# A change to a kernel

A Trainium2 kernel in raw Bass. Each change is traced through the code before it is run; then its result is given, and at the end why.

## The inputs

From the reference program:

~~~python
kernel_name = 'mk_macaron_d4_jaxref_r8_9ecdd6'
~~~

The reference program's inputs, by name, type and shape:

~~~text
L0_attn_x: float32 [4, 512, 128]
L0_attn_wq: float32 [128, 128]
L0_attn_bq: float32 [128]
L0_attn_wu: float32 [128, 128]
L0_attn_bu: float32 [128]
L0_ffn_router_w: float32 [128, 8]
L0_ffn_w0_kernel: float32 [8, 128, 688]
L0_ffn_w1_kernel: float32 [8, 128, 688]
L0_ffn_wo_kernel: float32 [8, 688, 128]
L1_attn_attention_mask: int32 [4, 512]
L1_attn_Wk: float32 [128, 128]
L1_attn_bk: float32 [128]
L1_attn_Wka: float32 [128, 128]
L1_attn_bka: float32 [128]
L1_attn_Wv: float32 [128, 128]
L1_attn_bv: float32 [128]
L1_attn_gamma: float32 [128]
L1_attn_beta: float32 [128]
L1_ffn_w1_w: float32 [512, 128]
L1_ffn_w1_s: float32 [512]
L1_ffn_w2_w: float32 [512, 128]
L1_ffn_w2_s: float32 [512]
L1_ffn_h1_w: float32 [512, 512]
L1_ffn_h1_s: float32 [512]
L1_ffn_h2_w: float32 [512, 512]
L1_ffn_h2_s: float32 [512]
L1_ffn_w3_w: float32 [128, 512]
L1_ffn_w3_s: float32 [128]
L2_attn_Wq: float32 [128, 128]
L2_attn_bq: float32 [128]
L2_attn_Wk: float32 [128, 128]
L2_attn_bk: float32 [128]
L2_attn_Wv: float32 [128, 128]
L2_attn_bv: float32 [128]
L2_attn_Wo: float32 [128, 128]
L2_attn_bo: float32 [128]
L2_ffn_Wr: float32 [128, 8]
L2_ffn_br: float32 [8]
L2_ffn_W_up: float32 [4, 128, 341]
L2_ffn_b_up: float32 [4, 341]
L2_ffn_W_down: float32 [8, 341, 128]
L2_ffn_b_down: float32 [8, 128]
L3_attn_w_q: float32 [128, 128]
L3_attn_w_k: float32 [128, 128]
L3_attn_w_v: float32 [128, 128]
L3_attn_w_o: float32 [128, 128]
L3_ffn_Wr: float32 [128, 8]
L3_ffn_br: float32 [8]
L3_ffn_W1: float32 [8, 128, 512]
L3_ffn_b1: float32 [8, 512]
L3_ffn_W2: float32 [8, 512, 256]
L3_ffn_b2: float32 [8, 256]
L3_ffn_W3: float32 [8, 256, 128]
L3_ffn_b3: float32 [8, 128]
~~~

## The kernel

This version passes the check below. Parts that the changes do not touch are left out, as marked.

~~~python
from contextlib import ExitStack
import numpy as np
import concourse.bass as bass
from concourse import mybir
ALU = mybir.AluOpType
ACT = mybir.ActivationFunctionType
F32 = mybir.dt.float32
BF16 = mybir.dt.bfloat16
F32R = mybir.dt.float32r
I32 = mybir.dt.int32
U32 = mybir.dt.uint32
X = mybir.AxisListType.X
EPS = 1e-5
NT = 16
# ... lines 15 to 22 left out
        self.sem, self.n, self.value, self.counted = sem, 0, {}, False
    def tick(self, *key):
        self.n += 1
        self.value[key] = self.n
        return self.sem, 1
# ... lines 28 to 31 left out
    def at(self, *key):
        return self.sem, self.value[key] if self.counted else 1
    def now(self):
        return self.sem, self.n
# ... lines 36 to 38 left out
    def wait_ge(self, sem, value):
        if value and self.passed.get(sem.name, 0) < value:
            self.passed[sem.name] = value
            self.e.wait_ge(sem, value)
# ... lines 43 to 62 left out
def build(nc, ins, out):
    ctx = ExitStack()
    with ctx:
        signals = []
        def signal(name):
            signals.append(Signal(ctx.enter_context(nc.semaphore(name))))
# ... lines 69 to 71 left out
        bank = [wide[i // 2][:, i % 2 * 512:i % 2 * 512 + 512] for i in range(8)]
# ... lines 73 to 85 left out
        def take(name, n, dt=F32):
            size = -(-n * (2 if dt == BF16 else 4) // 64) * 64
            a = nc.sbuf_base
            for lo, hi in sorted(mem["used"]):
                if a < hi and a + size > lo:
                    a = hi
            assert a + size <= nc.sbuf_top, (name, n, a + size, nc.sbuf_top)
            mem["n"] += 1
            mem["used"].append((a, a + size))
            return nc.alloc_sbuf_tensor_at(f"{name}{mem['n']}", [128, n], dt, offset=a)[:, :]
# ... lines 96 to 103 left out
        def cF(name):
            a, b = CF_AT[name]
            return cf[:, a:b]
# ... lines 107 to 110 left out
        identb, tri, onesb = cB("ident"), cB("tri"), cB("ones")
        te3 = lambda z: z.rearrange("p (t e) -> p t e", e=8)
# ... lines 113 to 118 left out
        step, steppool = signal("dve_step"), signal("pool_step")
# ... lines 120 to 124 left out
        w_hi, w_set, w_lo, x_hi, x_set, x_lo = (signal(n) for n in ("w_hi", "w_set", "w_lo", "x_hi", "x_set", "x_lo"))
        mask_set, rank, slot_set, one_hot, dispatched = (signal(n) for n in ("mask_set", "rank", "slot_set", "one_hot", "dispatched"))
        up_done, gelu_set, down_done, y_done = (signal(n) for n in ("up_done", "gelu_set", "down_done", "y_done"))
        def transpose(e, o, i):
            p = i.shape[0]
            return e.transpose(o, i, ident[0:p, 0:p] if i.dtype == F32 else identb[0:p, 0:p])
# ... lines 131 to 278 left out
        def pre_l0(m):
# ... lines 280 to 283 left out
            hi, lo = XNr[1 - m % 2], XTr[1 - m % 2]
# ... lines 285 to 292 left out
        def l0_ffn(n, pre, prepare):
# ... lines 294 to 304 left out
            ex, tmp, diff, rest, q1, pos = (te3(take(s, 128)) for s in ("ex", "tmp", "diff", "rest", "q1_", "pos"))
            mx, vm = take("mx", 16), take("vm", 16)
            cnt = take("cnt", 64).rearrange("p (g e) -> p g e", e=8)
# ... lines 308 to 524 left out
            def dve(q):
                e = q.e
                t3 = lambda p: p[:, 0:128].rearrange("p (t e) -> p t e", e=8)
                def chain(a):
                    a.then_inc(*step.tick())
                    q.wait_ge(*step.now())
                def first_largest(v, mask, number, *shifted):
                    chain(e.tensor_reduce(mx, v, X, ALU.max))
                    e.tensor_tensor(diff, v, bc8(mx), ALU.subtract).then_inc(*step.tick(*shifted))
# ... lines 534 to 536 left out
                    e.tensor_tensor(mask, tmp, bc8(vm), ALU.is_equal).then_inc(*mask_set.tick(n, number))
# ... lines 538 to 547 left out
                q.wait_ge(*rank.at(n, "count"))
# ... lines 549 to 554 left out
                e.tensor_tensor(pos, q1, tmp, ALU.add).then_inc(*slot_set.tick(n))
                def one(t):
                    q.wait_ge(*slot_set.at(n))
                    q.wait_ge(*x_lo.at(n, 3))
                    e.tensor_tensor(d[t].rearrange("p (e c) -> p e c", e=8), iota[:, 1:65].unsqueeze(1).to_broadcast([128, 8, 64]),
                                    pos[:, t, :].unsqueeze(2).to_broadcast([128, 8, 64]), ALU.is_equal).then_inc(*one_hot.tick(n, t))
# ... lines 561 to 564 left out
                q.wait_ge(*w_lo.at(n, "pad"))
                e.scalar_tensor_tensor(G[:, :, 0:8], ex, 0.5, bc8(mx), ALU.mult, ALU.mult).then_inc(*gates_set.tick(n, "tokens"))
                def product(i, f):
# ... lines 568 to 570 left out
                    e.tensor_tensor(v, v, up_bank(i, f)[1] if f < 5 else up_bank(i, f)[0][64:112, :], ALU.mult).then_inc(*mul_set.tick(n, i, f))
                def low(i, f):
                    fn, r = L0T[f][1], ring(i, f)
                    q.wait_ge(*hid_hi.at(n, i, f))
                    e.tensor_tensor(hid[1][r][0:fn, :], qr[(6 * i + f) % 4][0:fn, :], hid[0][r][0:fn, :].bitcast(F32),
                                    ALU.subtract).then_inc(*hid_set.tick(n, i, f))
# ... lines 577 to 582 left out
                def weigh(k, r, p):
# ... lines 584 to 588 left out
                    e.tensor_tensor(eoq[r].rearrange("p (g n) -> p g n", g=4), p.rearrange("p (g n) -> p g n", g=4),
                                    gs[:, 4 * r:4 * r + 4, k:k + 1].to_broadcast([128, 4, 128]), ALU.mult).then_inc(*gates_set.tick(n, k, r))
                def eo_low(k, r):
                    q.wait_ge(*eo_hi.at(n, k, r))
                    e.tensor_tensor(eo[:, k, 4 * r:4 * r + 4, 1, :], eoq[r].rearrange("p (g n) -> p g n", g=4),
                                    eo[:, k, 4 * r:4 * r + 4, 0, :].bitcast(F32), ALU.subtract).then_inc(*eo_lo.tick(n, k, r))
# ... lines 595 to 630 left out
            def pool(q):
                e = q.e
                def split_in(i, k):
                    w, low = w_in[i % 3][k]
                    q.wait_ge(*w_hi.at(n, i, k))
                    e.tensor_tensor(low, w, wh[i % 2][k].bitcast(F32), ALU.subtract).then_inc(*w_lo.tick(n, i, k))
                def split_out(i):
# ... lines 638 to 640 left out
                    e.tensor_tensor(low[0:48, 640:], w[0:48, 640:], woh[i % 2][0:48, 640:].bitcast(F32),
                                    ALU.subtract).then_inc(*w_lo.tick(n, i, "out"))
# ... lines 643 to 649 left out
                e.memset(G[:, :, 8:32], 0.0).then_inc(*w_lo.tick(n, "pad"))
# ... lines 651 to 705 left out
        def pre_l1(m):
# ... lines 707 to 709 left out
            raw = {s: both[s][0] for s in size}
            W = {s: (take(s + "h", size[s], F32R), both[s][1]) for s in size}
            v4 = lambda z: z.rearrange("p (k n) -> p k n", k=4)
            def sp(q):
                e = q.e
                for s in ("w1", "w2"):
                    e.dma_start(raw[s], ins[s + "T"]).then_inc(*pre_in[m % 2].land(m))
                for s in ("h1", "h2"):
                    e.dma_start(v4(raw[s]), ins[s + "T"].rearrange("(k p) n -> p k n", p=128)).then_inc(*pre_in[m % 2].land(m))
# ... lines 719 to 722 left out
            def act(q):
                q.wait_ge(*pre_in[m % 2].at(m))
                for s in raw:
                    q.e.copy(W[s][0], raw[s]).then_inc(*w_hi.tick(m, s))
            def dve(q):
                q.wait_ge(*pre_in[m % 2].at(m))
                for s in raw:
                    q.wait_ge(*w_hi.at(m, s))
                    q.e.tensor_tensor(W[s][1], raw[s], W[s][0].bitcast(F32), ALU.subtract).then_inc(*w_set.tick(m, s))
            return Pre(sp, (v4(w3), sc, s3, W), act=act, dve=dve)
        def l1_ffn(n, pre, prepare):
# ... lines 734 to 740 left out
            tmp = take("tmp", 512)
# ... lines 742 to 794 left out
            def act(q):
                e = q.e
                def halve_x(c):
                    if c >= 2:
                        q.wait_ge(*l1_b.at(n, c - 2, 3))
                    e.copy(xx[c % 2][0], xT[:, c * 512:(c + 1) * 512]).then_inc(*x_hi.tick(n, c))
# ... lines 801 to 810 left out
                def up(c):
                    for f in range(4):
# ... lines 813 to 817 left out
                        e.copy(h[:, f * 512:(f + 1) * 512], t).then_inc(*l1_h_hi.tick(n, c, f))
                    if c + 1 < CHUNKS:
                        halve_x(c + 1)
                def h1(c):
                    for f in range(4):
# ... lines 823 to 827 left out
                        e.copy(g[:, f * 512:(f + 1) * 512], t).then_inc(*l1_g_hi.tick(n, c, f))
# ... lines 829 to 845 left out
            def dve(q):
                e = q.e
                def halve_x(c):
                    q.wait_ge(*x_hi.at(n, c))
                    e.tensor_tensor(xx[c % 2][1], xT[:, c * 512:(c + 1) * 512], xx[c % 2][0].bitcast(F32), ALU.subtract).then_inc(*x_set.tick(n, c))
                def lower(i, f, t, done):
                    s = slice(f * 512, (f + 1) * 512)
                    e.tensor_tensor(hr[i][1][:, s], t, hr[i][0][:, s].bitcast(F32), ALU.subtract).then_inc(*done)
                def up(c):
                    for f in range(4):
# ... lines 856 to 858 left out
                        e.scalar_tensor_tensor(t, bank[place["b", c, f]], sc[:, 1, f:f + 1], t, ALU.mult, ALU.mult).then_inc(*l1_q.tick(n, "b", c, f))
# ... lines 860 to 868 left out
                def down(c):
                    for j in range(4):
# ... lines 871 to 873 left out
                        e.scalar_tensor_tensor(y, bank[place["down", c, j]][:, 0:128], 0.5, s3, ALU.mult, ALU.mult).then_inc(*step.tick(n, "down", c, j))
# ... lines 875 to 905 left out
        def pre_l1_attn(m):
# ... lines 907 to 933 left out
            def turn_dve(q, c):
                q.wait_ge(*w4_turn.at(c))
                q.e.tensor_scalar(xT[:, c * 512:(c + 1) * 512], bank[place["x", c]], cols[:, 0:1], cols[:, 1:2], ALU.mult,
                                  ALU.add).then_inc(*w4_xt.tick("x", c))
            def project_pe(q, c):
                s = slice(c * 512, (c + 1) * 512)
# ... lines 940 to 948 left out
            def project_act(q, c):
                s = slice(c * 512, (c + 1) * 512)
# ... lines 951 to 960 left out
            def project_pool(q, c):
                s = slice(c * 512, (c + 1) * 512)
                q.wait_ge(*key_set.at("w", c))
                q.e.tensor_tensor(kk[:, s], kw[:, s], keys[c % 2], ALU.mult).then_inc(*kk_set.tick(c))
# ... lines 965 to 970 left out
            def dve(q):
                q.wait_ge(*pre_in[m % 2].at(m))
                q.e.tensor_scalar(cols[:, 3:4], cols[:, 3:4], 128 ** -0.5, None, ALU.mult).then_inc(*step.tick("bias"))
# ... lines 974 to 978 left out
        def l1_attn(n, pre, prepare):
# ... lines 980 to 984 left out
            ones = cF("onesrow")
# ... lines 986 to 1007 left out
            def dve(q):
                e = q.e
                def pool_keys(c):
                    s = slice(c * 512, (c + 1) * 512)
                    q.wait_ge(*key_set.at("w", c))
                    e.tensor_tensor_scan(cum[:, s], ones, kw[:, s], 0.0, ALU.mult, ALU.add).then_inc(*step.tick())
# ... lines 1014 to 1017 left out
                    e.tensor_tensor(kk[:, s], kk[:, s], cum[:, s], ALU.mult).then_inc(*step.tick())
                    q.wait_ge(*step.now())
                    e.tensor_tensor_scan(cum[:, s], ones, kk[:, s], 0.0, ALU.mult, ALU.add).then_inc(*step.tick())
                    q.wait_ge(*step.now())
                    e.tensor_tensor(pr[:, s], cum[:, s], vals[:, s], ALU.mult).then_inc(*pool_set.tick(c))
# ... lines 1023 to 1053 left out
        l2_m_hi, l2_m_lo, l2_y = (signal(n) for n in ("l2_m_hi", "l2_m_lo", "l2_y"))
        found, counted, gate_set = (signal(n) for n in ("found", "counted", "gate_set"))
        l2_add = signal("l2_add")
        def pre_l2(m):
# ... lines 1058 to 1063 left out
            hi, lo = XNr[1 - m % 2], XTr[1 - m % 2]
# ... lines 1065 to 1075 left out
            def early(q, k):
                e = q.e
                q.wait_ge(*pre_in[m % 2].at(m))
                if k == 0:
                    e.tensor_copy(wuh, wu).then_inc(*w_lo.tick(m, "up high"))
                    q.wait_ge(*w_lo.now())
                    e.tensor_tensor(wul, wu, wuh.bitcast(F32), ALU.subtract).then_inc(*w_lo.tick(m, "up"))
                else:
                    r, o = slice(0, 128 if k < 3 else 86), slice((k - 1) * 1024, k * 1024)
                    e.tensor_copy(wdh[r, o], wd[r, o]).then_inc(*w_lo.tick(m, "down high", k))
                    q.wait_ge(*w_lo.now())
                    e.tensor_tensor(wdl[r, o], wd[r, o], wdh[r, o].bitcast(F32), ALU.subtract).then_inc(*w_lo.tick(m, "down", k))
            def halve_act(q, c):
                q.wait_ge(*xt_set.at(m, c))
                q.e.copy(cut(hi, c), cut(XT[m % 2], c)).then_inc(*x_hi.tick(m, c))
            def halve_pool(q, c):
                q.wait_ge(*x_hi.at(m, c))
                q.e.tensor_tensor(cut(lo, c), cut(XT[m % 2], c), cut(hi, c).bitcast(F32), ALU.subtract).then_inc(*x_lo.tick(m, c))
            return Pre(sp, (wrb, bu, (wuh, wul), (wdh, wdl), (hi, lo)), route=wr, early=early, halve_act=halve_act, halve_pool=halve_pool)
        def l2_ffn(n, pre, prepare):
            m = n + 1
# ... lines 1097 to 1137 stand in the diff
                    o, fn = g * FM + L2T[f][0], rows(f)
                    cut = slice(i // 4 * 512, i // 4 * 512 + 512)
                    q.wait_ge(*x_lo.at(n, i // 4))
                    q.wait_ge(*w_lo.at(n, "up"))
                    if k >= 3:
                        q.wait_ge(*gelu_set.at(n, *ups[k - 3]))
                    mm3(e, bank[k % 3][0:fn, :], part(whu, slice(None), slice(o, o + fn)),
                        part(xs, slice(None), cut)).then_inc(*up_done.tick(n, i, f))
                def down(i, j):
                    p = y_bank(i, j // 2)[:, j % 2 * 256:j % 2 * 256 + 256]
                    if j % 2 == 0 and i >= 2:
                        q.wait_ge(*(l2_y.at(n, i - 2, j // 2) if i - 2 < SAVED else l2_add.at(n, i - 2, 1, j + 1)))
                    for f in range(3):
                        fn = rows(f) + (f == 2)
                        o, w = f * 512 + j * 128, f * 1024 + i % 4 * 256
                        q.wait_ge(*l2_m_lo.at(n, i, f))
                        q.wait_ge(*w_lo.at(n, "down", f + 1))
                        a = mm3(e, p, part(hl[i % 3], slice(0, fn), slice(o, o + 128)), part(whd, slice(0, fn), slice(w, w + 256)),
                                start=(f == 0), stop=(f == 2))
                    a.then_inc(*down_done.tick(n, i, j))
# ... lines 1158 to 1163 stand in the diff
                        down(i, k)
                    elif i == 13:
                        for c in range(3):
                            finish_pe(q, m, c, stage, nxt)
                finish_pe(q, m, 3, stage, nxt)
# ... lines 1169 to 1176 stand in the diff
                    if i >= 2:
                        q.wait_ge(*l2_m_lo.at(n, i - 2, f))
                    q.wait_ge(*up_done.at(n, i, f))
# ... lines 1180 to 1186 stand in the diff
                    q.wait_ge(*down_done.at(n, i, 2 * p + 1))
                    e.copy(ysb[i][:, p * 512:(p + 1) * 512], y_bank(i, p)).then_inc(*l2_y.tick(n, i, p))
                for s, i, k in order:
                    if s == "up":
                        up(i, k)
                    elif s == "down" and k % 2 == 1 and i < SAVED:
                        save(i, k // 2)
                    elif s == "end" and i == 13:
                        for c in range(3):
                            finish_act(q, m, c, stage, nxt)
                finish_act(q, m, 3, stage, nxt)
            def dve(q):
                e = q.e
                def chain(a):
                    a.then_inc(*step.tick())
                    q.wait_ge(*step.now())
                q.wait_ge(*logits.at(n))
                q.wait_ge(*pre_in[n % 2].at(n))
# ... lines 1205 to 1240 stand in the diff
                        for j in range(4):
                            t = 4 * c + j
                            y = ysb[i][:, j * 256:(j + 1) * 256] if i < SAVED else y_bank(i, j // 2)[:, j % 2 * 256:j % 2 * 256 + 256]
                            if h == 0:
                                q.wait_ge(*(l2_y.at(n, i, j // 2) if i < SAVED else down_done.at(n, i, j | 1)))
                            if h == 1 or g > 0:
                                q.wait_ge(*l2_add.at(n, i - 1 + h, 1 - h, j))
                            e.scalar_tensor_tensor(x[:, t, :], y[:, h * 128:h * 128 + 128], gate[:, t, 2 * g + h:2 * g + h + 1], x[:, t, :],
                                                   ALU.mult, ALU.add).then_inc(*l2_add.tick(n, i, h, j))
                    if g == 3:
# ... lines 1251 to 1261 stand in the diff
                    q.wait_ge(*l2_m_hi.at(n, i, f))
                    e.tensor_tensor(l[0:fn, o], mid[i % 2][0:fn, o], h[0:fn, o].bitcast(F32), ALU.subtract).then_inc(*l2_m_lo.tick(n, i, f))
                for s, i, k in order:
                    if s == "up":
                        low(i, k)
                    elif s == "end" and i in (9, 11, 13):
                        finish_pool(q, m, (i - 9) // 2, nxt)
                finish_pool(q, m, 3, nxt)
            def sp(q):
                q.wait_ge(*found.at(n, 0))
                nxt.sp(q)
# ... lines 1273 to 1282 left out
        pr_mm, pr_q, pr_k, pr_v, pr_eq, pr_ek, pr_bias = (signal("lin_" + n) for n in ("mm", "q", "k", "v", "eq", "ek", "bias"))
# ... lines 1284 to 1297 left out
        def l2_attn(n, pre, prepare):
# ... lines 1299 to 1301 left out
            q_, tq, o, k_, tk, v = (take(s, 2048) for s in ("lq", "tq", "lo", "lk", "tk", "lv"))
            kv = take("kv", 512)
            nxt = prepare(m)
            bc4 = lambda z: z.unsqueeze(1).to_broadcast([128, 4, 128])
            r4 = lambda z: z.rearrange("p (t n) -> p t n", t=4)
            sl = lambda c: slice(c * 512, (c + 1) * 512)
            tl = lambda c, j: slice(c * 512 + j * 128, c * 512 + (j + 1) * 128)
# ... lines 1309 to 1360 left out
            def act(q):
# ... lines 1362 to 1368 left out
                for c in range(CHUNKS):
# ... lines 1370 to 1372 left out
                    e.copy(o[:, sl(c)], bank[place["read", c]]).then_inc(*lin_o.tick(c))
# ... lines 1374 to 1376 left out
            def dve(q):
                e = q.e
                def project(c):
# ... lines 1380 to 1387 left out
                    e.tensor_tensor(r4(k_[:, s]), r4(p), bc4(bkb), ALU.add).then_inc(*pr_k.tick(c))
# ... lines 1389 to 1392 left out
                    e.tensor_tensor(r4(v[:, s]), r4(p), bc4(bvb), ALU.add).then_inc(*pr_v.tick(c))
# ... lines 1394 to 1396 left out
                def outer(c):
                    q.wait_ge(*lin_outer.at(c))
                    e.tensor_tensor(kv[:, c * 128:(c + 1) * 128], bank[place["outer", c]][:, 0:128], cF("blockdiag"), ALU.mult).then_inc(*lin_kv.tick(c))
                def add(c):
# ... lines 1401 to 1403 left out
                    e.tensor_tensor(xc, xc, r4(bank[place["out", c]]), ALU.add).then_inc(*xsum.tick(m, c))
# ... lines 1405 to 1459 left out
        def l3_ffn(n, pre, prepare):
# ... lines 1461 to 1467 left out
            tmp, mask, mh, wi, cmp8 = (te3(take(s, 128)) for s in ("tmp", "mask", "mh", "wi", "cmp"))
            mx, vm, te, slf, here = (take(s, 16) for s in ("mx", "vm", "te", "slf", "here"))
            mb = take("mb", 128, BF16)
            tot, ahead = take("tot", 128), take("ahead", 128)
# ... lines 1472 to 1482 left out
            et = lambda z: z.rearrange("p (e t) -> p e t", e=8)
# ... lines 1484 to 1499 left out
            def pe(q):
# ... lines 1501 to 1503 left out
                e.matmul(bank[2][:, 0:128], onesb, mb, start=True, stop=True).then_inc(*rank.tick(n))
# ... lines 1505 to 1554 left out
            def act(q):
# ... lines 1556 to 1558 left out
                e.copy(xh[0], xn[:, :, :].rearrange("p t n -> p (t n)")).then_inc(*x_hi.tick(n))
                def fetch(i):
# ... lines 1561 to 1563 left out
                    e.copy(xr[i % 2][0], place["fetch", i, 0][:, 0:256]).then_inc(*x_hi.tick(n, i))
                    q.wait_ge(*ex_load[i % 4].at(n, i))
                    e.copy(wh[i % 2][0][0], wb[i % 4][0]).then_inc(*w_hi.tick(n, i, 1))
                    if i >= 2:
                        q.wait_ge(*down_done.at(n, i - 2, 1))
                    e.copy(wh[i % 2][1][0], wb[i % 4][1].rearrange("p k n -> p (k n)")).then_inc(*w_hi.tick(n, i, 2))
# ... lines 1570 to 1592 left out
            def dve(q):
                e = q.e
                def chain(a):
                    a.then_inc(*step.tick())
                    q.wait_ge(*step.now())
# ... lines 1598 to 1604 left out
                chain(e.tensor_tensor_scan(ahead, cF("scanreset"), tot, 0.0, ALU.mult, ALU.add))
# ... lines 1606 to 1608 left out
                chain(e.tensor_tensor_scan(cum, cF("onesrow")[:, 0:8], n8, 0.0, ALU.mult, ALU.add))
                chain(e.tensor_tensor(cmp8, cum.unsqueeze(1).to_broadcast([128, NT, 8]), te3(cF("i16")), ALU.is_le))
                chain(e.tensor_reduce(te, cmp8, X, ALU.add))
                e.tensor_scalar(te.bitcast(I32), te, 7.0, None, ALU.min).then_inc(*l3_te.tick(n))
# ... lines 1613 to 1620 left out
                def fetch(i):
                    if i < EARLY:
# ... lines 1623 to 1626 left out
                        for t in range(NT):
                            e.tensor_scalar(hot[i][:, t * 256:(t + 1) * 256], iota[:, 0:256], here[:, t:t + 1], None,
                                            ALU.is_equal).then_inc(*one_hot.tick(n, i, t))
                    q.wait_ge(*x_hi.at(n, i))
                    e.tensor_tensor(xr[i % 2][1], place["fetch", i, 0][:, 0:256], xr[i % 2][0].bitcast(F32),
                                    ALU.subtract).then_inc(*x_set.tick(n, i, 0))
                    q.wait_ge(*w_hi.at(n, i, 1))
                    e.tensor_tensor(wh[i % 2][0][1], wb[i % 4][0], wh[i % 2][0][0].bitcast(F32), ALU.subtract).then_inc(*w_set.tick(n, i, 1))
                    q.wait_ge(*w_hi.at(n, i, 2))
                    e.tensor_tensor(wh[i % 2][1][1], wb[i % 4][1].rearrange("p k n -> p (k n)"), wh[i % 2][1][0].bitcast(F32),
                                    ALU.subtract).then_inc(*w_set.tick(n, i, 2))
                def up(i):
                    for f in range(4):
# ... lines 1640 to 1645 left out
                        e.tensor_tensor(hr[i % 2][1][:, s], v, hr[i % 2][0][:, s].bitcast(F32), ALU.subtract).then_inc(*l3_h.tick(n, i, f))
                def last(i):
# ... lines 1648 to 1651 left out
                    e.tensor_tensor(yr[i % 2], place["last", i, 0][:, 0:256].rearrange("p (h n) -> p h n", h=2),
                                    wb[i % 4][4].unsqueeze(1).to_broadcast([128, 2, 128]), ALU.add).then_inc(*l3_y.tick(n, i, 0))
# ... lines 1654 to 1666 left out
            def pool(q):
                e = q.e
                q.wait_ge(*x_hi.at(n))
                e.tensor_tensor(xh[1], xn[:, :, :].rearrange("p t n -> p (t n)"), xh[0].bitcast(F32), ALU.subtract).then_inc(*x_lo.tick(n))
# ... lines 1671 to 1686 left out
            def sp(q):
                e = q.e
                def load_w(i):
# ... lines 1690 to 1695 left out
                    one = lambda name: ins[name][ex]
                    done = ex_load[i % 4]
                    e.dma_start(u, one("L3_ffn_W1").rearrange("a p n -> (a p) n")).then_inc(*done.land(n, i))
                    e.dma_start(v, one("L3_ffn_W2").rearrange("a (k p) n -> (a p) k n", p=128)).then_inc(*done.land(n, i))
                    e.dma_start(w, one("L3_ffn_W3").rearrange("a (k p) n -> (a p) k n", p=128)).then_inc(*done.land(n, i))
                    e.dma_start(bc, one("b12c").rearrange("a p n -> (a p) n")).then_inc(*done.land(n, i))
                    e.dma_start(b3, one("L3_ffn_b3").to_broadcast([128, 128])).then_inc(*done.land(n, i))
# ... lines 1703 to 1741 left out
        def pre_attention(kind, m):
# ... lines 1743 to 1761 left out
            def act(q):
# ... lines 1763 to 1765 left out
                q.e.copy(parts[1], rem).then_inc(*qk_second.tick(m, 0))
                q.wait_ge(*qk_rest.at(m, 0))
                q.e.copy(parts[2], rem).then_inc(*qk_third.tick(m, 0))
            def dve(q):
# ... lines 1770 to 1773 left out
                e.tensor_tensor(rem, full, parts[0], ALU.subtract).then_inc(*qk_rem.tick(m, 0))
                q.wait_ge(*qk_second.at(m, 0))
                e.tensor_tensor(rem, rem, parts[1], ALU.subtract).then_inc(*qk_rest.tick(m, 0))
# ... lines 1777 to 1781 left out
        def attention(kind, n, pre, prepare):
# ... lines 1783 to 1814 left out
            order = []
            def ahead(i):
# ... lines 1817 to 1889 left out
            def pe(q):
# ... lines 1891 to 1943 left out
                def stage_o(t, k):
# ... lines 1945 to 1947 left out
                    for b in range(4):
# ... lines 1949 to 1952 left out
                        else:
                            q.wait_ge(*ve_set.at(n, NT - 1))
# ... lines 1955 to 1959 left out
                def turn(c, p):
# ... lines 1961 to 1972 left out
                if kind == 3:
                    for t in range(NT):
                        project_v(t)
                    q.wait_ge(*ve_set.at(n, NT - 1))
# ... lines 1977 to 2010 left out
            def act(q):
                e = q.e
                def project(i, k):
                    rem, parts, full = sbuf[i % n_buf]
                    if k == 0:
# ... lines 2016 to 2019 left out
                        else:
                            if i >= n_buf:
                                q.wait_ge(*scr_in[i - n_buf].at(n))
                            e.copy(parts[0], bank[place_p["proj", i]]).then_inc(*qk_high.tick(n, i))
                    elif k == 2:
                        q.wait_ge(*qk_rem.at(n, i))
                        e.copy(parts[1], rem).then_inc(*qk_second.tick(n, i))
                    elif k == 4:
                        q.wait_ge(*qk_rest.at(n, i))
                        e.copy(parts[2], rem).then_inc(*qk_third.tick(n, i))
                def put(t, b):
# ... lines 2031 to 2034 left out
                    e.copy(queries(pieces[(t // 4) % 2][0][96:K], t, b), i_).then_inc(*at_mrow.tick(n, t, b))
                def values(t):
# ... lines 2037 to 2039 left out
                    e.copy(vq[t % 2], bank[7]).then_inc(*at_v.tick(n, t))
# ... lines 2041 to 2050 left out
                def turn(c, p):
# ... lines 2052 to 2054 left out
                    e.copy(otr[c % 2], p).then_inc(*at_oT.tick(n, c))
                for i, k in proj:
                    project(i, k)
                if kind == 3:
                    q.wait_ge(*ve_one.at(n))
                    for t in range(NT):
                        q.wait_ge(*ve_mm.at(n, t))
                        e.copy(ve[:, t, :, 0:8], bank[place_p["v", t]][:, 0:128].rearrange("p (h d) -> p h d", h=16)).then_inc(*ve_set.tick(n, t))
# ... lines 2063 to 2083 left out
            def dve(q):
                e = q.e
                def project(i, k):
# ... lines 2087 to 2090 left out
                    elif k == 1:
                        q.wait_ge(*(qk_first if kind == 0 else qk_high).at(n, i))
                        e.tensor_tensor(rem, full if kind == 0 else bank[place_p["proj", i]], parts[0], ALU.subtract).then_inc(*qk_rem.tick(n, i))
                    elif k == 3:
                        q.wait_ge(*qk_second.at(n, i))
                        e.tensor_tensor(rem, rem, parts[1], ALU.subtract).then_inc(*qk_rest.tick(n, i))
                def order_keys(i, lo, hi, key):
                    q.wait_ge(*rows_in.at(n))
                    q.wait_ge(*(k_first.at(n) if (i, lo) == (0, 0) else k_src.at(n, i)))
                    if i >= 2:
                        q.wait_ge(*at_b.at(n, 4 * i - 5, 7, 1))
                    e.tensor_copy(pieces[i % 2][1][0:96, :].rearrange("p (g c t) -> p g c t", g=16, c=16)[:, 4 * lo:4 * hi, :, :],
                                  src[0:96, :].rearrange("p (c g t) -> p g c t", g=16, c=16)[:, 4 * lo:4 * hi, :, :]).then_inc(*k_set.tick(n, i, key))
# ... lines 2104 to 2112 left out
                def split(t):
# ... lines 2114 to 2119 left out
                    e.tensor_scalar(p0, v(mxa[t % 3]), -1.0, None, ALU.mult).then_inc(*step.tick())
                    q.wait_ge(*step.now())
                    e.scalar_tensor_tensor(v(mneg), v(mxa[t % 3]), -1.0, p0, ALU.mult, ALU.subtract).then_inc(*step.tick())
# ... lines 2123 to 2125 left out
                    e.tensor_tensor(p2, v(mneg), p1, ALU.subtract).then_inc(*at_split.tick(n, t))
# ... lines 2127 to 2165 left out
            def pool(q):
                e = q.e
                def close(t):
                    dst = osb[:, t, :].rearrange("p (c d) -> p c d", d=8) if kind == 0 else osb[:, :, t * 8:t * 8 + 8]
                    q.wait_ge(*at_rc.at(n, t))
                    e.tensor_tensor(dst, ot[t % 2].rearrange("p (c m) -> p c m", m=32)[:, :, 0:8],
                                    rcs[t % 2].unsqueeze(2).to_broadcast([128, 16, 8]), ALU.mult).then_inc(*at_norm.tick(n, t))
                def add_bias(c):
                    xc = x[:, 4 * c:4 * c + 4, :]
                    q.wait_ge(*pre_in[n % 2].at(n))
                    e.tensor_tensor(xc, xc, bub.unsqueeze(1).to_broadcast([128, 4, 128]), ALU.add).then_inc(*at_bias.tick(n, c))
# ... lines 2177 to 2193 left out
            def sp(q):
                e = q.e
                def load_run(i, o, side, p0, p1, lo, hi, done, key):
# ... lines 2197 to 2201 left out
                    else:
                        o, v = o[:, lo:hi, :], v[:, 4 * i + lo:4 * i + hi, :]
# ... lines 2204 to 2206 left out
                def load_queries(i, lo, hi):
                    if i >= 2:
                        q.wait_ge(*at_b.at(n, 4 * i - 5, 7, 1))
                    done = q_first if (i, lo) == (0, 0) else q_load[i % 2]
                    for r in (0, 24, 48):
                        load_run(i, pieces[i % 2][0][r:r + 24, :], 0, 0, 3, lo, hi, done, () if done is q_first else (i,))
                def load_keys(i, lo, hi):
                    if kind == 0:
                        if i >= 1:
                            q.wait_ge(*k_set.at(n, i - 1, 1 if i == 1 else 3))
                        dst, done = src, k_first if (i, lo) == (0, 0) else k_src
                    else:
                        if i >= 2:
                            q.wait_ge(*at_b.at(n, 4 * i - 5, 7, 1))
                        dst, done = pieces[i % 2][1], k_first if (i, lo) == (0, 0) else k_load[i % 2]
                    for j, p0, p1 in ((0, 0, 3), (1, 1, 3), (1, 0, 1), (2, 2, 3), (2, 0, 2)):
                        r = 24 * j + 8 * ((p0 - j) % 3)
                        load_run(i, dst[r:r + 8 * (p1 - p0), :], len(ws) - 1, p0, p1, lo, hi, done, () if done is k_first else (i,))
# ... lines 2225 to 2232 left out
                if kind == 0:
                    e.dma_start(src[72:96, :].bitcast(F32), rows[0:24]).then_inc(*rows_in.land(n))
                    for lo, hi in parts0:
                        load_keys(0, lo, hi)
                        load_queries(0, lo, hi)
# ... lines 2238 to 2243 left out
                else:
                    for lo, hi in parts0:
                        load_queries(0, lo, hi)
                        load_keys(0, lo, hi)
# ... lines 2248 to 2250 left out
                for s, i, u in order:
# ... lines 2252 to 2286 left out
        for n in range(LAST):
            mem["used"] = list(held[n])
            s, nxt = made[n][1](n, nxt, prepare)
            stages.append((s, nxt))
# ... lines 2291 to 2353 left out
        for s in signals:
            s.n, s.counted = 0, True
        block = ctx.enter_context(nc.Block())
        @block.sync
        def _(e):
            sp_program(Queue(e))
        @block.gpsimd
        def _(e):
            pool_program(Queue(e))
        @block.scalar
        def _(e):
            act_program(Queue(e))
        @block.vector
        def _(e):
            dve_program(Queue(e))
        @block.tensor
        def _(e):
            pe_program(Queue(e))
def constants():
    f, b = {}, {}
    r = np.arange(128)
    f["ident"] = np.eye(128)
# ... lines 2376 to 2383 stand in the diff
    f["i16"] = np.tile(np.repeat(np.arange(16), 8), (128, 1))
    f["blockdiag"] = (r[:, None] // 8 == r[None, :] // 8)
    b["ident"] = np.eye(128)
    b["tri"] = r[:, None] < r[None, :]
    b["ones"] = np.ones((128, 128))
    s = np.zeros((128, 32))
    for part in range(3):
        for d in range(8):
            s[part * 8 + d, d] = 1
    s[96, 8] = 1
    b["sel"] = s
    def pack(d):
        at, o = {}, 0
# ... lines 2397 to 2399 left out
        return np.concatenate([np.asarray(v, np.float32) for v in d.values()], 1).astype(np.float32), at
    return pack(f), pack(b)
def key_rows(blocks):
    z = np.zeros((24 + 3 * blocks, 8192), np.uint16)
    for part in range(3):
        for kb in range(blocks):
            z[24 + part * blocks + kb, (np.arange(8192) % 512) // (512 // blocks) == kb] = 0x3F80
    return z.view(np.float32)
# ... lines 2408 to 2419 left out
def kernel(**inputs):
# ... lines 2421 to 2423 left out
    arrays = {n: np.ascontiguousarray(inputs[n]) for n in _INS}
    for n, src in _TRANSPOSED.items():
        arrays[n] = np.ascontiguousarray(np.transpose(inputs[src]))
    for n in ("w1_s", "w2_s", "h1_s", "h2_s"):
        arrays[n] = np.ascontiguousarray(np.reshape(inputs["L1_ffn_" + n], (4, 128)).T)
    bup = np.zeros((128, 4, 3), np.float32)
    for f, (f0, fn) in enumerate(L2T):
        bup[0:fn, :, f] = np.transpose(inputs["L2_ffn_b_up"][:, f0:f0 + fn])
    arrays["bup"] = bup
    arrays["b12c"] = np.ascontiguousarray(np.concatenate(
        [np.transpose(np.reshape(inputs["L3_ffn_" + n], (8, -1, 128)), (0, 2, 1)) for n in ("b1", "b2")], 2))
    arrays["key_rows0"], arrays["key_rows3"] = key_rows(1), key_rows(4)
    arrays["const_f"], arrays["const_b"] = CONST_F, CONST_B
    ins = {n: nc.dram_tensor(f"in_{n}", a.shape, mybir.dt.from_np(a.dtype), kind="ExternalInput").ap()
           for n, a in arrays.items()}
    ins["scratch"] = nc.dram_tensor("scratch", (2, 16, 24, 2048), BF16, kind="Internal").ap()
    ins["sorted_x"] = nc.dram_tensor("sorted_x", (3840, 128), F32, kind="Internal").ap()
    ins["sorted_y"] = nc.dram_tensor("sorted_y", (3840, 128), F32, kind="Internal").ap()
# ... lines 2442 to 2445 left out
~~~

## The check

Each version is built for the chip and then run in the instruction-level simulator with its race detector on. The run must end, and the outputs must be finite and agree with the reference within bounds. A version can fail by a data race, a semaphore race, a deadlock, NaN or inf, wrong values, a read of memory that it has not written, or a refusal by the build. The simulator fills memory that was never written with NaN and refuses most reads of bytes that still belong to an earlier tile. The race detector takes semaphore waits and drains, with what follows from them, as order. Queue order serves between TensorE's matmuls and transposes, except in the row-tile case below; on another engine it does not order a compute instruction's write after an earlier compute instruction's read, whatever the distance. It also counts as data races, when nothing orders them, two engines on one PSUM bank and 32-partition quadrant, reads included; two matmuls from different row tiles of one tiling mode into one bank and quadrant; and two Pool instructions in which different Q7 cores both read or both write the same 16 partitions, the cores being counted from each operand's start partition. A wait on an engine's compute instruction covers its earlier compute instructions. Most reads of SBUF or PSUM bytes last written under another tensor's name are refused, padding included.

## Change 1, to the kernel above

~~~diff
--- before.py
+++ after.py
@@ -1097,41 +1097,46 @@
             SAVED = 11
             wrb, bu, whu, whd, xs = pre.buf
             raw, tmp, gate = (te3(take(s, 128)) for s in ("raw", "tmp", "gate"))
-            mx, cnt, need = take("mx", 16), take("cnt", 24), take("need", 8)
-            cmpb = take("cmp", 384, BF16)
+            mx, cnt, need = take("mx", 16), take("cnt", 4), take("need", 1)
+            rawT, gtT, eqT, pref = (take(s, 128) for s in ("rawT", "gtT", "eqT", "pref"))
+            junk = [take("junk", 128, BF16) for _ in range(3)]
             mid = [take("mid", 3 * 512) for _ in range(2)]
             hl = [fine("mid", 3 * 512) for _ in range(3)]
             ysb = [take("ysb", 1024) for _ in range(SAVED)]
-            sel = [take("sel", 32).rearrange("p (j e) -> p j e", e=8) for _ in range(2)]
-            cand = take("cand", 24).rearrange("p (j e) -> p j e", e=8)
-            tot, ahead = take("tot", 128), take("ahead", 128)
+            sel, cand = [take("sel", 4) for _ in range(2)], take("cand", 3)
             nxt = prepare(m)
-            cmp_t = lambda o: cmpb[:, o:o + 128].rearrange("p (t e) -> p t e", e=8)
-            b8 = lambda z: z.unsqueeze(1).to_broadcast([128, NT, 8])
             bits = list(range(28, -1, -2))
             rows = lambda f: 128 if f < 2 else 85
             ups = [(i, f) for i in range(16) for f in range(3)]
             up_at = {u: k for k, u in enumerate(ups)}
-            order, counts, since = [("up", *u) for u in ups[0:6]], 0, 9.0
+            order = [("up", 0, 0), ("turn", 0, 0), ("up", 0, 1), ("up", 0, 2), ("count", 0, 0), ("up", 1, 0), ("up", 1, 1), ("up", 1, 2)]
+            asked = [("count", s, 0) for s in range(1, 16)] + [("back", 0, 0)]
+            since = 9.0
             for i in range(16):
                 for j in range(4):
                     for item, size in [(("down", i, j), 1.25)] + ([(("up", i + 2, j), 0.7)] if i + 2 < 16 and j < 3 else []):
-                        if since > 2.6 and counts < 16:
-                            order.append(("count", counts, 0))
-                            counts, since = counts + 1, 0.0
+                        if since > 2.2 and asked:
+                            order.append(asked.pop(0))
+                            since = 0.0
                         order.append(item)
                         since += size
                 order.append(("end", i, 0))
             y_bank = lambda i, p: bank[4 + (2 * i + p) % 4]
             def pe(q):
                 e = q.e
+                def turn_probabilities():
+                    q.wait_ge(*found.at(n, "raw"))
+                    transpose(e, bank[3][:, 0:128], raw.rearrange("p t e -> p (t e)")).then_inc(*counted.tick(n, "raw"))
+                def turn_gates():
+                    q.wait_ge(*gate_set.at(n))
+                    transpose(e, bank[3][:, 0:128], pref).then_inc(*counted.tick(n, "gates"))
                 def count(s):
                     q.wait_ge(*found.at(n, s))
                     if s < 15:
-                        a = e.matmul(bank[3][:, 0:384], onesb, cmpb[:, 0:384], start=True, stop=True)
+                        a = e.matmul(bank[3][:, 0:3], cF("same"), cnt[:, 0:3], start=True, stop=True)
                     else:
-                        e.matmul(bank[3][:, 0:256], onesb, cmpb[:, 0:256], start=True, stop=True)
-                        a = e.matmul(bank[3][:, 256:384], tri, cmpb[:, 128:256], start=True, stop=True)
+                        e.matmul(bank[3][:, 0:1], cF("same"), cnt[:, 0:1], start=True, stop=False)
+                        a = e.matmul(bank[3][:, 0:1], cF("earlier"), cnt[:, 1:2], start=False, stop=True)
                     a.then_inc(*counted.tick(n, s))
                 def up(i, f):
                     g, k = i % 4, up_at[i, f]
@@ -1158,6 +1163,10 @@
                 for s, i, k in order:
                     if s == "count":
                         count(i)
+                    elif s == "turn":
+                        turn_probabilities()
+                    elif s == "back":
+                        turn_gates()
                     elif s == "up":
                         up(i, k)
                     elif s == "down":
@@ -1169,8 +1178,6 @@
             def act(q):
                 e = q.e
                 router_act(q, n, tmp)
-                for h, l in hl:
-                    e.copy(h[64:128, 1024:1536], cF("onesrow")[64:128, :]).then_inc(*l2_m_hi.tick(n, "ones"))
                 def up(i, f):
                     fn, o = rows(f), slice(f * 512, (f + 1) * 512)
                     z = mid[i % 2][0:fn, o]
@@ -1180,7 +1187,7 @@
                     e.activation(z, bank[up_at[i, f] % 3][0:fn, :], ACT.Silu, bias=bu[0:fn, i % 4, f:f + 1]).then_inc(*gelu_set.tick(n, i, f))
                     if i >= 3:
                         q.wait_ge(*down_done.at(n, i - 3, 3))
-                    q.wait_ge(*l2_m_hi.at(n, "ones"))
+                    q.wait_ge(*w_lo.at(n, "ones"))
                     q.wait_ge(*gelu_set.now())
                     e.copy(hl[i % 3][0][0:fn, o], z).then_inc(*l2_m_hi.tick(n, i, f))
                 def save(i, p):
@@ -1205,36 +1212,32 @@
                 lg = te3(lg_sb[:, :])
                 chain(e.tensor_tensor(tmp, lg, wrb.unsqueeze(1).to_broadcast([128, NT, 8]), ALU.add))
                 router_dve(q, n, tmp, raw, tmp, mx)
-                chain(e.memset(sel[0][:, 3, :], 0.0))
-                r4 = raw.unsqueeze(1).to_broadcast([128, 3, NT, 8])
+                e.memset(sel[0][:, 3:4], 0.0).then_inc(*found.tick(n, "raw"))
+                q.wait_ge(*counted.at(n, "raw"))
+                chain(e.tensor_copy(rawT, bank[3][:, 0:128]))
                 for s, bit in enumerate(bits):
-                    now, lo = sel[s % 2], sel[s % 2][:, 3, :]
+                    now, lo = sel[s % 2], sel[s % 2][:, 3:4]
                     for j in range(3):
-                        a = e.tensor_scalar(cand[:, j, :].bitcast(I32), lo.bitcast(I32), (j + 1) << bit, None, ALU.bitwise_or)
+                        a = e.tensor_scalar(cand[:, j:j + 1].bitcast(I32), lo.bitcast(I32), (j + 1) << bit, None, ALU.bitwise_or)
                     chain(a)
-                    e.tensor_tensor(cmpb.rearrange("p (j t e) -> p j t e", j=3, e=8), r4, cand.unsqueeze(2).to_broadcast([128, 3, NT, 8]),
-                                    ALU.is_ge).then_inc(*found.tick(n, s))
+                    for j in range(3):
+                        a = e.tensor_scalar(junk[j], rawT, cand[:, j:j + 1], 0.0, ALU.is_ge, ALU.add, accum_out=cnt[:, j:j + 1])
+                    a.then_inc(*found.tick(n, s))
                     q.wait_ge(*counted.at(n, s))
-                    chain(e.tensor_reduce(cnt.rearrange("p (j e) -> p j e", e=8),
-                                          bank[3][:, 0:384].rearrange("p (j t e) -> p j e t", j=3, e=8), X, ALU.add))
-                    chain(e.scalar_tensor_tensor(now[:, 0:3, :], cnt.rearrange("p (j e) -> p j e", e=8), 256.0, cand, ALU.is_ge, ALU.mult))
-                    chain(e.tensor_reduce(sel[1 - s % 2][:, 3, :], now.rearrange("p j e -> p e j"), X, ALU.max))
-                lo = sel[1][:, 3, :]
-                gt, eq = cmp_t(0), cmp_t(128)
-                e.tensor_tensor(gt, raw, b8(lo), ALU.is_gt)
-                e.tensor_tensor(eq, raw, b8(lo), ALU.is_equal).then_inc(*found.tick(n, 15))
+                    chain(e.scalar_tensor_tensor(now[:, 0:3], bank[3][:, 0:3], 256.0, cand, ALU.is_ge, ALU.mult))
+                    chain(e.tensor_reduce(sel[1 - s % 2][:, 3:4], now, X, ALU.max))
+                lo = sel[1][:, 3:4]
+                e.tensor_scalar(gtT, rawT, lo, 0.0, ALU.is_gt, ALU.add, accum_out=cnt[:, 0:1])
+                e.tensor_scalar(eqT, rawT, lo, 0.0, ALU.is_equal, ALU.add, accum_out=cnt[:, 1:2]).then_inc(*found.tick(n, 15))
+                q.wait_ge(*found.now())
+                e.tensor_tensor_scan(pref, cF("onesrow")[:, 0:128], eqT, 0.0, ALU.mult, ALU.add)
                 q.wait_ge(*counted.at(n, 15))
-                et = lambda z: z.rearrange("p (e t) -> p e t", e=8)
-                chain(e.tensor_copy(et(tot), bank[3][:, 128:256].rearrange("p (t e) -> p e t", e=8)))
-                chain(e.tensor_reduce(cnt[:, 0:8], bank[3][:, 0:128].rearrange("p (t e) -> p e t", e=8), X, ALU.add))
-                e.tensor_scalar(need, cnt[:, 0:8], -1.0, 256.0, ALU.mult, ALU.add)
-                chain(e.tensor_tensor_scan(ahead, cF("scanreset"), tot, 0.0, ALU.mult, ALU.add))
-                chain(e.tensor_tensor(ahead, ahead, tot, ALU.subtract))
-                chain(e.tensor_tensor(tmp, te3(bank[3][:, 256:384]), ahead.rearrange("p (e t) -> p t e", e=8), ALU.add))
-                chain(e.tensor_tensor(tmp, tmp, b8(need), ALU.is_lt))
-                chain(e.tensor_tensor(tmp, tmp, eq, ALU.mult))
-                chain(e.tensor_tensor(tmp, gt, tmp, ALU.add))
-                chain(e.scalar_tensor_tensor(gate, tmp, 0.5, raw, ALU.mult, ALU.mult))
+                chain(e.tensor_scalar(need, bank[3][:, 0:1], -1.0, 256.0, ALU.mult, ALU.add))
+                chain(e.scalar_tensor_tensor(eqT, pref, need, eqT, ALU.is_le, ALU.mult))
+                chain(e.tensor_tensor(gtT, gtT, eqT, ALU.add))
+                e.scalar_tensor_tensor(pref, gtT, 0.5, rawT, ALU.mult, ALU.mult).then_inc(*gate_set.tick(n))
+                q.wait_ge(*counted.at(n, "gates"))
+                chain(e.tensor_copy(gate, te3(bank[3][:, 0:128])))
                 for i in range(16):
                     c, g = i // 4, i % 4
                     for h in range(2):
@@ -1251,11 +1254,10 @@
                         finish_dve(q, m, c, nxt, ready=l2_add.at(n, i, 1, 3))
             def pool(q):
                 e = q.e
-                for k in range(3):
-                    q.wait_ge(*l2_m_hi.at(n, "ones"))
-                    o = slice(1024, 1536)
-                    e.tensor_tensor(hl[k][1][64:128, o], cF("onesrow")[64:128, :], cF("onesrow")[64:128, :], ALU.subtract).then_inc(*steppool.tick())
-                q.wait_ge(*steppool.now())
+                for h, l in hl:
+                    one = cF("onesrow")[64:128, :]
+                    e.tensor_tensor(l[64:128, 1024:1536], one, one, ALU.subtract)
+                    e.tensor_copy(h[64:128, 1024:1536], one).then_inc(*w_lo.tick(n, "ones"))
                 def low(i, f):
                     fn, o = rows(f), slice(f * 512, (f + 1) * 512)
                     h, l = hl[i % 3]
@@ -2376,8 +2378,8 @@
     f["iota"] = np.tile(np.arange(512), (128, 1))
     f["mhalf"] = np.full((128, 16), -0.5)
     f["ridx"] = np.tile(8 - np.arange(8), (128, 16))
-    g, e = np.arange(16)[:, None] // 2, np.arange(8)[None, :]
-    f["coff"] = np.tile(((e // 2) * 128 + ((e % 2) ^ (g % 2)) * 64 + 1).reshape(1, 128), (128, 1))
+    f["same"] = (r[:, None] % 8 == r[None, :] % 8)
+    f["earlier"] = f["same"] & (r[:, None] < r[None, :])
     f["onesrow"] = np.ones((128, 512))
     f["scanreset"] = np.tile((np.arange(128) % 16 != 0), (128, 1))
     f["k256"] = np.tile(256 * np.arange(8), (128, 8))
~~~

### Trace

1. Hunks in order.
- Buffers: `cnt` shrinks to 4 columns and `need` to 1. `rawT, gtT, eqT, pref` (128 fp32 each) and three bf16 `junk` are new. `sel` and `cand` become 4 and 3 columns. `cmp`, `tot` and `ahead` go.
- `order`: "turn" follows up(0,0), count 0 follows up(0,2), and counts 1..15 plus "back" are placed at `since > 2.2`.
- pe: two fp32 transposes into bank[3], and counts through `cF("same")` and `cF("earlier")`.
- act: the ones copies into `h` go, and the wait moves to `w_lo.at(n, "ones")`.
- dve: the search runs on [128,1] columns with `accum_out`, and `gate` comes back by a transpose.
- pool: the ones of `h` and the zeros of `l` are written at once, with the `l2_m_hi` wait and the `steppool.now()` wait both removed.
- constants: `coff` goes, `same` and `earlier` come.

2. Layout. `raw` is [token p, (t e)], so the transpose gives row r = 8t+e, column p. `same[k,m]` is k%8 == m%8, so out[m,j] sums `cnt[k,j]` over the 16 rows of one expert, which is the count over 2048 tokens. Each partial is at most 128, an exact integer. The columns are fp32 [128,3] against a stationary fp32 [128,128], which is legal.

3. Does the search lose `lo` when no candidate qualifies? At s=0, `now` is sel[0] and its column 3 was memset to 0. `now[:, 0:3]` takes the kept candidates, and the max reads all four columns of `now`, column 3 included. s=1 uses sel[1], and s=14 (bit 0) writes sel[1] column 3. `lo = sel[1][:, 3:4]` agrees, with 15 steps in all.

4. Ties. At s=15, column 0 first gets the expert's total of gt with start=True, then the eq counts of rows k<m of the same expert. `need` = 256 − gt − earlier eq. `pref` is the inclusive scan of eqT. `pref is_le need` times eqT keeps the first ones in token order 128t+p. The factor 0.5 and `rawT` follow, and the second transpose returns [p,(t e)] to `te3(bank[3])`. The values are right. Both matmuls go to the same bank and quadrants in queue order, and the second has start=False where the bits are set.

5. DVE ordering. The three accumulating instructions write different `junk` and different `cnt` columns. The last increments `found`, and PE's wait covers the earlier two. DVE waits on counted(s), so rewriting `cnt` at s+1 follows PE's read. `cand` is rewritten only after the chained scalar_tensor_tensor. The scan into `pref` has no increment, but the chained `need` instruction comes later on the same engine and its wait covers it. `eqT` is read by the scan after `found.now()`. The memset of sel[0] carries `found "raw"`, and counted "raw" returns through PE. The accumulator outputs are fp32, only the discarded `junk` is bf16, and `need` reads a single PSUM input.

6. Bank 3. `up` uses 0..2 and y_bank 4..7. The rawT copy is chained before found 0, so PE's count 0 follows it. `need` is chained before gate_set, so the gates transpose follows that read. The gate copy is chained before any l2_add, so later users that follow the adds are after it.

7. Deadlock? One i adds 4×1.25 + 3×0.7 = 7.1. Emission comes after 2.2 to 3.2 units, so the 16 asked items end around i=6. The first down needing an add is i=13 (i−2 = 11 = SAVED). "back" is long past, and the 11 earlier groups need only `l2_y`. ACT and Pool ignore "turn" and "back". No cycle forms.

8. ACT side. `w_lo.tick(n, "ones")` is called three times with one key, so the stored value is the third. ACT waits for all three before writing h[0:85, 1024:1536] over rows 64..84. Pool's `low(i, 2)` writes l[0:85], overlapping the zeros in rows 64..84. It waits on l2_m_hi(n,i,f), raised after ACT's `w_lo` wait, so it is ordered through ACT. Row 85 of `h` and `l` reaches PE through l2_m_lo, which covers earlier Pool work. The removed `steppool` wait is thus replaced.

9. Pool's entry to the stage. Question: do the new writes into `hl` hit previous-stage scratch still in use? Pool's previous work closes with the halving of chunk 3, `q.wait_ge(*x_hi.at(m, c))`. That follows the final x, hence the previous stage's compute, as far as the printed lines show. The exact call order in l2_attn's pool is left out.

10. Same place, Q7 cores. The new first instruction is `e.tensor_tensor(l[64:128, 1024:1536], one, one, ...)` with operands starting at partition 64. The check counts cores from the start partition, so core 0 reads and writes 64..79. The instruction before it, `halve_pool` of chunk 3 (`cut(hi, c)`, `cut(lo, c)`), appears to span the partitions from 0, so core 4 serves 64..79. The Trainium skill's GPSIMD page says consecutive Pool instructions are no barrier between Q7 cores. Two different cores then both read and both write partitions 64..79.

11. Is there a wait between them? Before, `q.wait_ge(*l2_m_hi.at(n, "ones"))` stood there. ACT raised it after router_act, which needs the logits. Now the `for h, l in hl` loop starts straight after `e = q.e`. No printed line waits on `x_lo` in Pool. The pair is unordered unless an unseen stage driver adds a wait. After the ones, `low` is ordered by step 8, so only the entry is exposed.

12. Space. Removed: 128+64+768+256+128+1024 = 2368 B. Added: 64+64+2048+768+128+64 = 3136 B. The growth is 768 B, plus 512 B for constants. The total cannot be formed from the printed lines. Uses of `coff` elsewhere are not printed either. L0 compares `pos` with iota 1..64 per expert, which does not suggest `coff`.

13. Weighing. Arithmetic, bank use and DVE order hold. The exposed place is Pool's entry, where start-64 instructions follow a start-0 instruction with no wait. By the check's rule on Q7 cores this would be reported as a data race. The uncertainty is in the left-out end of the previous Pool program and in whether the rule needs the same bytes. Space and `coff` are lesser risks. The forecast is a data race between Pool instructions.

Verdict before the run: it fails with a data race (chance of passing: 46 in 100).

### Result

The version passed the check. It also gave the right result on a Trainium2 chip.

## Why change 1 passed

A near version failed with a data race:

~~~text
RaceCondition: Single-core race (core 0)
WRITE(junk253_305) without proper synchronization with prior op WRITE(junk253_305) which is DVE instruction #1302, but this WRITE is only synchronized with DVE instructions through #1301.
[cut]
~~~

From that version to this one:

~~~diff
--- before.py
+++ after.py
@@ -1100,5 +1100,5 @@
             mx, cnt, need = take("mx", 16), take("cnt", 4), take("need", 1)
             rawT, gtT, eqT, pref = (take(s, 128) for s in ("rawT", "gtT", "eqT", "pref"))
-            junk = take("junk", 128, BF16)
+            junk = [take("junk", 128, BF16) for _ in range(3)]
             mid = [take("mid", 3 * 512) for _ in range(2)]
             hl = [fine("mid", 3 * 512) for _ in range(3)]
@@ -1222,5 +1222,5 @@
                     chain(a)
                     for j in range(3):
-                        a = e.tensor_scalar(junk, rawT, cand[:, j:j + 1], 0.0, ALU.is_ge, ALU.add, accum_out=cnt[:, j:j + 1])
+                        a = e.tensor_scalar(junk[j], rawT, cand[:, j:j + 1], 0.0, ALU.is_ge, ALU.add, accum_out=cnt[:, j:j + 1])
                     a.then_inc(*found.tick(n, s))
                     q.wait_ge(*counted.at(n, s))
~~~

The search now runs three `tensor_scalar` instructions in a row on the Vector engine with no wait between them: `for j in range(3):` ... `accum_out=cnt[:, j:j + 1]`. Each has two outputs. The counts go to separate columns of `cnt`. The elementwise result is thrown away, but it is still a write, and `junk = [take("junk", 128, BF16) for _ in range(3)]` gives each its own bytes.

The near version had one `junk`. Its message names a WRITE of `junk253_305` against a prior WRITE of the same tensor, DVE instruction #1302, with order only through #1301. So two writes, both on DVE, lacked a wait, and queue order did not serve. The two differing hunks change nothing but that buffer.

Reuse across steps is ordered as well. `a.then_inc(*found.tick(n, s))` sits on the last of the three, PE waits on it before counting, and DVE waits on `counted.at(n, s)` before it goes on. A wait on an engine's compute instruction covers its earlier compute instructions, so the next step's writes to `junk[0..2]` and `cnt` follow. The rule comes from the message and from the check's statement of order. The VectorE page agrees in part: its DRAIN does not make a same-engine read-after-write safe. It does not speak of two writes. Harm on a chip from the shared `junk` is not run.

The trace in hindsight. The forecast of step 13 was wrong, and it rested on steps 10 and 11. They paired `e.tensor_tensor(l[64:128, 1024:1536], one, one, ALU.subtract)` with `halve_pool`, supposed to be the Pool instruction just before. The check's printed rule speaks of the same 16 partitions and does not say whether the same bytes are needed. The supposed pair names `cut(hi, c)`, `cut(lo, c)` on one side and `hl` and `onesrow` on the other. `hi, lo = XNr[1 - m % 2], XTr[1 - m % 2]` are not `hl`, and step 10 never compared tensors. The pass shows that no such race was reported. Whether that is because the bytes differ, or because left-out lines put another instruction or a wait between the two, the printed code does not settle.

Step 5 did visit the deciding place and noted "write different `junk`", which closes it, though it did not say that one shared buffer would race.

Step 12's byte counts hold. With sizes rounded up to 64, 2368 B go and 3136 B come, `sel` and `cand` included, so the growth is 768 B. Among the constants `coff` (128 columns) goes and `same` and `earlier` (256 columns) come, 512 B more.

To carry over. When back-to-back Vector instructions keep only their `accum_out`, check that their discarded elementwise outputs also go to separate bytes or have a wait between them. Before claiming a race between Q7 cores, establish which Pool instructions really meet, which 16 partitions different cores both read or both write, and that no wait or drain stands between them.
